# A change to a kernel

A Trainium2 kernel in Tile. Each change is traced through the code before it is run; then its result is given, and at the end why.

## The inputs

The reference program's inputs, by name, type and shape:

~~~text
x: float32 [4, 8, 512, 512]
L0_conv_Wq: float32 [512, 512]
L0_conv_bnq_g: float32 [512]
L0_conv_bnq_b: float32 [512]
L0_conv_bnq_m: float32 [512]
L0_conv_bnq_v: float32 [512]
L0_conv_Wk: float32 [512, 512]
L0_conv_bnk_g: float32 [512]
L0_conv_bnk_b: float32 [512]
L0_conv_bnk_m: float32 [512]
L0_conv_bnk_v: float32 [512]
L0_conv_Wv: float32 [512, 512]
L0_conv_bnv_g: float32 [512]
L0_conv_bnv_b: float32 [512]
L0_conv_bnv_m: float32 [512]
L0_conv_bnv_v: float32 [512]
L0_conv_Wp: float32 [512, 512]
L0_conv_bnp_g: float32 [512]
L0_conv_bnp_b: float32 [512]
L0_conv_bnp_m: float32 [512]
L0_conv_bnp_v: float32 [512]
L0_conv_bias_table: float32 [1023, 8]
L0_conv_gate_scale: float32 [512]
L0_conv_gate_shift: float32 [512]
L1_conv_w: float32 [8, 1, 13, 13]
L2_conv_weight: float32 [8, 8, 3, 3]
L2_conv_bias: float32 [8]
L3_conv_weight: float32 [8, 8, 3, 3]
L3_conv_bias: float32 [8]
~~~

## The kernel

This version passes the check below. Parts that the changes do not touch are left out, as marked.

~~~python
import math
from contextlib import ExitStack
import numpy as np
import concourse.bass as bass
import concourse.tile as tile
from concourse import bass_isa, mybir
from concourse._compat import with_exitstack
from concourse.masks import make_identity
F32 = mybir.dt.float32
BF16 = mybir.dt.bfloat16
F16 = mybir.dt.float16
F32R = mybir.dt.float32r
# ... lines 13 to 15 left out
PSUM = bass.MemoryType.PSUM
P = 128
T, B, N, D, H = 4, 8, 512, 512, 8
DH = D // H
NC = N // P
SQ = 32
G = 4
PAIR = B // G
EPS = 1e-5
MAX_Q = 127.0
ROUND = 12582912.0
K1, R1 = 13, 6
PH, NV = 4, D // 4
W1_IN, W1_OUT = 28, 16
W1_N = N // W1_OUT
X1_R, X1_U = N + 2 * R1, (D + 2 * R1) // PH
SHIFTS = 4
# ... lines 33 to 62 stand in the diff
    slide = np.zeros((K1, PH, W1_IN + W1_OUT - 1, PH), np.float32)
    for d in range(K1):
        slide[d, np.arange(PH), W1_OUT - 1 + d, np.arange(PH)] = 1
    eye = np.zeros((P // PH, PH, SHIFTS, W1_OUT, PH), np.float32)
# ... lines 67 to 79 stand in the diff
    x_in = i["x"]
    x1d = [[tc.dram_tile([X1_R, PH * X1_U], F32, name=f"x1_{t}_{b}") for b in range(B)] for t in range(T)]
    x2d = [tc.dram_tile([N * B, D], F32, name=f"x2_{t}") for t in range(T)]
    const = ctx.enter_context(tc.tile_pool(name="const", bufs=1))
    small = ctx.enter_context(tc.tile_pool(name="small", bufs=2))
    n_c = i["c128"].shape[1] - SHIFTS * M1
    c128 = const.tile([P, n_c], F32, name="c128")
    nc.gpsimd.dma_start(c128, i["c128"][:, :n_c])
    at = 0
    def part(n):
# ... lines 90 to 97 stand in the diff
    avg = const.tile([P, P], F32, name="avg")
    nc.vector.memset(avg, 1.0 / n_half)
    avg_quarter = const.tile([P, P], F32, name="avg_quarter")
    nc.vector.memset(avg_quarter, 0.5 / n_half)
    avg_same = const.tile([P, P], F32, name="avg_same")
    neg_half = const.tile([P, 4 * G], F32, name="neg_half")
    nc.vector.memset(neg_half, -0.5)
    def group_steps(stats, n_groups, n, mask, weights, psum, name, n_each=D // 2, bufs=2):
        mean, m2 = stats[:, :, :, 1], stats[:, :, :, 2]
        gs = [P, n_groups]
        buf = small.tile([P, n_groups, n], F32, tag="gbuf", name=f"gbuf_{name}")
        part_sum = small.tile(gs, F32, tag="gsum", name=f"gsum_{name}")
        m = small.tile(gs, F32, tag=f"gmean_{bufs}", name=f"gmean_{name}", bufs=bufs)
        r = small.tile(gs, F32, tag=f"grstd_{bufs}", name=f"grstd_{name}", bufs=bufs)
        masks = mask.unsqueeze(1).to_broadcast([P, n_groups, n]) if mask is not None else None
        def over_partitions(src):
            nc.vector.tensor_reduce(part_sum, src, AX.X, ALU.add)
            yield
            ps = psum.tile(gs, F32, tag="misc", name=f"gps_{name}")
            nc.tensor.matmul(ps, lhsT=weights, rhs=part_sum, start=True, stop=True)
            yield
            return ps
        if mask is None:
            nc.vector.tensor_copy(m, (yield from over_partitions(mean)))
        else:
            nc.vector.tensor_mul(buf, mean, masks)
            nc.vector.tensor_copy(m, (yield from over_partitions(buf)))
        nc.vector.tensor_sub(buf, mean, m.unsqueeze(2).to_broadcast([P, n_groups, n]))
        nc.vector.tensor_mul(buf, buf, buf)
        nc.vector.scalar_tensor_tensor(
            buf, m2, 1.0 / n_each, buf, op0=ALU.mult, op1=ALU.add
        )
        if mask is not None:
            nc.vector.tensor_mul(buf, buf, masks)
        nc.vector.tensor_scalar_add(r, (yield from over_partitions(buf)), EPS)
        nc.gpsimd.tensor_tensor(r, r, neg_half[:, :n_groups], op=ALU.pow)
        return m, r
    def group_stats(*args, **kwargs):
        steps = group_steps(*args, **kwargs)
        while True:
            try:
                next(steps)
            except StopIteration as end:
# ... lines 141 to 147 stand in the diff
        m, r = group_stats(
            st1[g].rearrange("p t b c k (h z) -> p t (b c k h) z", z=3), T, PAIR * NC * 4, None,
            avg_quarter, psum, f"x1_{g}", n_each=D // 4,
        )
        nc.vector.tensor_copy(r1[:, g, :], r)
# ... lines 153 to 158 stand in the diff
        )
    nc.vector.tensor_scalar_mul(avg_same, same, 1.0 / n_half)
# ... lines 161 to 177 stand in the diff
        layer1.group(0)
        for g in range(1, G):
            if g == 1:
                with ExitStack() as behind:
# ... lines 182 to 194 stand in the diff
):
    nc = tc.nc
    half_scale = 0.5 / math.sqrt(D)
    ps_mm = s.enter_context(tc.tile_pool(name="ps_mm", bufs=4, space=PSUM))
    ps_b = s.enter_context(tc.tile_pool(name="ps_b", bufs=2, space=PSUM))
    ps_1 = s.enter_context(tc.tile_pool(name="ps_1", bufs=1, space=PSUM))
    wpool = s.enter_context(tc.tile_pool(name="w0", bufs=1))
    n_x1 = W1_N * X1_U
    wv = shared.tile([P, NC * D], F32, tag="v", name="w_v")
    wkq = shared.tile([P, max(2 * NC * D, n_x1)], F32, tag="kq", name="w_kq")
    wT = {
        n: w.rearrange("p (c d) -> p c d", c=NC)
        for n, w in (("v", wv), ("k", wkq[:, : NC * D]), ("q", wkq[:, NC * D : 2 * NC * D]))
    }
    eye = shared.tile([K1_P, SHIFTS, M1], F32, name="eye")
    c_twice = {n: wpool.tile([P, D], F32, name=f"c2_{n}") for n in "vkp"}
    toep = [wpool.tile([P, H, NC * P + N - P], BF16, name=f"toep_{j}") for j in range(3)]
    wpT = [wpool.tile([P, NC, D], F32R, name=f"wp_{j}") for j in range(2)]
    cols = wpool.tile([P, len(COLS), NC], F32, name="cols")
    a_half = wpool.tile([P, 4, NC], F32, name="a_half")
    c_half = wpool.tile([P, 4, NC], F32, name="c_half")
    xp = s.enter_context(tc.tile_pool(name="x0", bufs=6))
    xqp = s.enter_context(tc.tile_pool(name="xq0", bufs=1))
    small0 = s.enter_context(tc.tile_pool(name="s0", bufs=4))
    x1p = s.enter_context(tc.tile_pool(name="x1p", bufs=2))
    state = s.enter_context(tc.tile_pool(name="state", bufs=1))
    work = s.enter_context(tc.tile_pool(name="work", bufs=1))
    def load_weights(n, engine):
        rows = i[f"wT_{n}"].rearrange("(q c a) e -> q a c e", c=NC, a=SQ)
        for q in range(P // SQ):
            engine.dma_start(wT[n][q * SQ : (q + 1) * SQ], rows[q])
    nc.scalar.dma_start(cols.rearrange("p a b -> p (a b)"), i["cols"])
    bn = cols[:, :16, :].rearrange("p (n s) c -> p n s c", s=4)
    def batch_norms():
        neg_half = wpool.tile([P, 4, NC], F32, name="nh0")
# ... lines 230 to 235 left out
        nc.vector.scalar_tensor_tensor(
            c, bn[:, :3, 2, :], -1.0, a_half[:, :3, :], op0=ALU.mult, op1=ALU.mult
        )
        op = nc.vector.scalar_tensor_tensor(
            c, bn[:, :3, 1, :], 0.5, c, op0=ALU.mult, op1=ALU.add
        )
        return op.ins
    def as_rows_of(cols):
        n = cols.shape[1]
        ps = ps_mm.tile([n, P], F32, tag="mm", name="ps_rows")
        nc.tensor.transpose(ps, cols, ident)
        rows = wpool.tile([4 * NC, P], F32, tag="rows", name="rows", bufs=2)
        nc.scalar.copy(rows[:n], ps)
        return rows[:n]
    def along_free(rows, j):
        n = rows.shape[0]
        ps = ps_mm.tile([P, D], F32, tag="mm", name="ps_free")
        for c in range(NC):
            at = NC * j + c
# ... lines 255 to 261 left out
    def prepare_in(n):
        j = "qkvp".index(n)
        scale = along_free(a_rows, j)
# ... lines 265 to 268 left out
    def split_bias():
        n_e = n_h // 3
        parts = tc.dram_tile([3, H * n_h], BF16, name="bias_parts")
        src = state.tile([3 * H, n_e], F32, tag="h_o", name="bias_table")
        nc.scalar.dma_start(src, bass.AP(i["table"].tensor, 0, [[n_e, 3 * H], [1, n_e]]))
        part = state.tile([3 * H, 3, n_e], BF16, tag="h_p", name="bias_part")
# ... lines 275 to 299 left out
    def prepare_out(wp32):
        gate_scale, gate_shift = cols[:, 16, :], cols[:, 17, :]
        shift = ps_1.tile([P, NC], F32, tag="misc", name="shift")
# ... lines 303 to 315 left out
        scale = work.tile([P, D], F32, tag="v", name="scale_p", bufs=3)
# ... lines 317 to 329 left out
    def load_x(b, t, name):
        got = []
        for c in range(NC):
            xt = xp.tile([P, D], F32, tag="x", name=f"{name}_{b}_{t}_{c}")
# ... lines 334 to 336 left out
    def load_quarters(b, t):
        xt = xqp.tile([P, N // SQ, P], F32, tag="xq", name=f"xq_{b}_{t}")
        rows = x_in[t, b].rearrange("(j s) (q f) -> q s j f", s=SQ, f=P)
# ... lines 340 to 342 left out
    def as_rows(xt):
        flat = xt.rearrange("p j f -> p (j f)")
# ... lines 345 to 372 left out
    def potential(ps, n, c, t):
        before = c_twice[n] if t == 0 else h_of[n][:, c, :]
# ... lines 375 to 395 left out
    def project_in(n, c, xn, got, t):
        ps = ps_mm.tile([P, D], F32, tag="mm", name="ps_in")
        cut = slice(c * P, (c + 1) * P)
        for k in range(NC):
            lhsT, rhs = (wT["q"][:, k, cut], xn[k]) if n == "q" else (xn[k][:, cut], wT[n][:, k, :])
            mm = nc.tensor.matmul(ps, lhsT=lhsT, rhs=rhs, start=k == 0, stop=k == NC - 1)
# ... lines 402 to 410 left out
        kv = ps_1.tile([P, NC, P], F32, tag="misc", name="ps_kv")
# ... lines 412 to 452 left out
    def project_out(so, c, xt, b, t):
        dst = x1d[t][b]
        last = D + 2 * R1 - 1
        ps = ps_mm.tile([P, D], F32, tag="mm", name="ps_out")
# ... lines 457 to 464 left out
        by_phase = xt.rearrange("p (v g) -> p g v", g=PH)
# ... lines 466 to 483 left out
        flat = x1.rearrange("p f u -> p (f u)")
        at = R1 + c * P
# ... lines 486 to 493 left out
    last = len(steps) - 1
    norms, xs, xns = {}, {}, {}
# ... lines 496 to 503 left out
    def transpose(n, k):
        if n <= last:
            b, t = steps[n]
            if k == 0:
                m, r = norms[b // PAIR, t]
                flat = xs[n].rearrange("p j f -> p (j f)")
# ... lines 510 to 513 left out
    def load(n):
        if n <= last:
            xs[n] = load_quarters(*steps[n])
# ... lines 517 to 521 left out
    def start_layer1():
        band = shared.tile([K1_P, W1_OUT, B, SHIFTS, PH], F32, tag="v", name="band1")
# ... lines 524 to 542 left out
    first = []
    h_of = {n: state.tile([P, NC, N], F32, tag=f"h_{n}", name=f"h_{n}") for n in "vkq"}
    for n in range(-1, last + 1):
# ... lines 546 to 564 left out
        for a, name in enumerate("vkq"):
            for c in range(NC):
                if n + 1 <= last:
                    did = project_in(name, c, xns[n + 1], spikes, steps[n + 1][1])
# ... lines 569 to 595 left out
def bands1(tc, i, band1d, w_sum, eye, psum, state):
    nc = tc.nc
    n_s = SHIFTS * PH
    n_w, n_p = K1 + 2 * (PH - 1), K1 * PH
    scratch = state.tile([P, 2 * P + B * n_w + PH * n_p + B], F32, tag="h_p", name="bands1")
    at = 0
    def part(n_part, n):
        nonlocal at
        at += n
        return scratch[:n_part, at - n : at]
    zeros, band = part(K1_P, P), part(n_p, P)
    w1 = part(K1, B * n_w).rearrange("k (c d) -> k c d", c=B)
    c13 = part(K1, PH * n_p).rearrange("k (f j) -> k f j", f=PH)
    rows = part(K1, B)
# ... lines 610 to 613 left out
    taps = w1[:, :, PH - 1 : PH - 1 + K1]
# ... lines 615 to 621 left out
    ps = psum.tile([n_p, P], F32, tag="mm", name="ps_band")
# ... lines 623 to 629 left out
    row = W1_OUT * P
# ... lines 631 to 636 left out
    ps = psum.tile([P, B], F32, tag="mm", name="ps_sum")
    nc.tensor.matmul(ps, lhsT=zeros[:K1, :], rhs=rows, start=True, stop=True)
    nc.vector.tensor_copy(w_sum, ps)
def load_image(nc, xt, src):
    row, n_half = PH * X1_U, W1_N // 2
# ... lines 642 to 649 left out
def image_bands(nc, bt, band, b, r, eye):
    for z in range(SHIFTS):
        split = [x.rearrange("p (r o) -> p r o", o=PH) for x in (bt[:, z, :], eye[:, z, :])]
# ... lines 653 to 655 left out
class Layer1:
    def __init__(
        self, s, tc, x1d, x2d, avg, group_steps, r1, mr1, st2, m2, r2, most, w_sum, head, ps_1, pool
    ):
        nc = tc.nc
        self.__dict__.update(
            nc=nc, x1d=x1d, x2d=x2d, avg=avg, group_steps=group_steps, r1=r1, mr1=mr1, st2=st2, m2=m2,
            r2=r2, most=most, ps_1=ps_1, w_sum=w_sum,
# ... lines 664 to 670 left out
    def image(self, g, b, t, off):
# ... lines 672 to 674 left out
        if (b, t) == (0, 0):
            xt, bt = self.head
        else:
            xt = self.xp.tile([K1_P, W1_N, X1_U], F32, tag="x", name=f"x1_{b}_{t}")
# ... lines 679 to 682 left out
        for a in range(n_half // N_PS1):
            ps = self.ps_c.tile([P, N_PS1 * NV], F32, tag="conv", name="ps_conv1")
            for z in range(SHIFTS):
                for q in range(2):
                    w0 = q * n_half + a * N_PS1
                    mm = nc.tensor.matmul(
# ... lines 689 to 695 left out
            at = b % PAIR
            nc.vector.bn_stats(self.st2[:, t, b, a, :], xo[:, a, :])
            for end, op in ((hi, ALU.max), (lo, ALU.min)):
                args = end[:, t, at, a : a + 1], xo[:, a, :], AX.X, op
                if (b, t, a) == (B - 1, T - 1, n_half // N_PS1 - 1):
                    self.last_ends.append(args)
                else:
                    op = nc.vector.tensor_reduce(*args)
        if (b, t) == (0, 0):
            self.started = mm.ins, op.ins
        dst = self.x2d[t]
        for q in range(2):
            for f in range(PH):
                engine = nc.gpsimd if f % 2 else nc.scalar
                engine.dma_start(
                    bass.AP(
                        dst.tensor, dst.offset + (q * n_half * W1_OUT * B + b) * D + f * NV,
                        [[B * D, W1_OUT], [W1_OUT * B * D, n_half], [1, NV]],
                    ),
                    xo[q * M1 + f : (q + 1) * M1 : PH, :, :].rearrange("p a (w v) -> p (a w) v", v=NV),
                )
    def group(self, g):
        nc = self.nc
        n_a = W1_N // 2 // N_PS1
        self.ends[g] = [
            self.bp.tile([P, T, PAIR, n_a], F32, tag=name, name=f"{name}_{g}") for name in ("hi", "lo")
        ]
        for b in range(g * PAIR, (g + 1) * PAIR):
            off = self.bp.tile([P, T], F32, tag="off", name=f"off_{b}")
            nc.vector.tensor_scalar(
                off, self.mr1[:, g, :], self.w_sum[:, b : b + 1], -1.0, op0=ALU.mult, op1=ALU.mult
            )
            for t in range(T):
                self.image(g, b, t, off)
                if g > 0 and b % PAIR == 0 and t == 0:
                    self.next_norm(g - 1)
    def next_norm(self, g):
        nc = self.nc
        n_a = W1_N // 2 // N_PS1
        steps = self.group_steps(
            self.st2[:, :, g * PAIR : (g + 1) * PAIR].rearrange(
                "p t b k (h z) -> p t (b k h) z", z=3
            ),
            T, PAIR * n_a * 2, None, self.avg, self.ps_1, f"x2_{g}",
        )
        while True:
            try:
                next(steps)
                if g == G - 1 and self.last_ends:
                    nc.vector.tensor_reduce(*self.last_ends.pop(0))
                next(steps)
            except StopIteration as end:
                m, r = end.value
                break
        nc.vector.tensor_copy(self.m2[:, :, g], m)
        nc.vector.tensor_copy(self.r2[:, :, g], r)
        every = [P, T, PAIR * n_a]
        hi, lo = (x.rearrange("p t b a -> p t (b a)") for x in self.ends.pop(g))
        nc.vector.tensor_sub(hi, hi, m.unsqueeze(2).to_broadcast(every))
        nc.vector.tensor_sub(lo, m.unsqueeze(2).to_broadcast(every), lo)
# ... lines 756 to 809 stand in the diff
    nc.vector.tensor_reduce(sw, wall, AX.X, ALU.max, apply_absolute_value=True)
    nc.vector.reciprocal(sw, sw)
    nc.vector.tensor_scalar_mul(sw, sw, MAX_Q)
# ... lines 813 to 859 stand in the diff
    ps_2 = s.enter_context(pool("ps_q", 3, space=PSUM))
    ps_3 = s.enter_context(pool("ps_r", 4, space=PSUM))
    wpool = s.enter_context(pool("w2", 2))
    one = wpool.tile([P, 1], F32, name="most_1")
    nc.vector.tensor_reduce(one, most, AX.X, ALU.max)
    ps = ps_1.tile([1, P], F32, tag="misc", name="ps_most")
    nc.tensor.transpose(ps, one, ident)
    top = wpool.tile([1, 1], F32, name="top")
    nc.vector.tensor_reduce(top, ps, AX.X, ALU.max)
    nc.vector.reciprocal(top, top)
    nc.vector.tensor_scalar_mul(top, top, MAX_Q)
    ones = wpool.tile([1, P], F32, name="ones_1")
    nc.vector.memset(ones, 1.0)
    ps = ps_1.tile([P, 1], F32, tag="misc", name="ps_top")
    nc.tensor.matmul(ps, lhsT=ones, rhs=top, start=True, stop=True)
    sx = wpool.tile([P, 1], F32, name="sx")
    nc.vector.tensor_copy(sx, ps)
    nc.vector.tensor_mul(w["inv"], sx, w["sw"])
    nc.vector.reciprocal(w["inv"], w["inv"])
    for mine, src in ((w["m"], m2), (w["r"], r2)):
        own = wpool.tile([P, T, G], F32, tag="own", name="own")
        nc.vector.tensor_mul(own, src, ind.unsqueeze(1).to_broadcast([P, T, G]))
        nc.vector.tensor_reduce(mine, own, AX.X, ALU.add)
    nc.vector.tensor_scalar_mul(w["r"], w["r"], sx)
# ... lines 884 to 988 stand in the diff
        ks = slice(ks.start, ks.stop, ks.step)
        total, squares = (w["sums"][t % 2][:, j, ks] for j in range(2))
        nc.vector.tensor_scalar_mul(total, total, 1.0 / D)
        for h in range(2):
            nc.vector.tensor_copy(st3[:, ks, 3 * h + 1], total)
        nc.vector.tensor_scalar(total, total, w["m"][:, t : t + 1], None, op0=ALU.subtract)
        nc.vector.tensor_mul(total, total, total)
        nc.vector.scalar_tensor_tensor(
            total, total, -1.0 * D, squares, op0=ALU.mult, op1=ALU.add
        )
        for h in range(2):
            nc.vector.tensor_scalar_mul(st3[:, ks, 3 * h + 2], total, 0.5)
# ... lines 1001 to 1096 stand in the diff
    a = {k: np.asarray(v) for k, v in inputs.items()}
    c128, c13, c24 = shape_constants()
    taps = (2, 1, 3, 0)
    arrays = {
        "x": a["x"],
        **{f"wT_{n}": a[f"L0_conv_W{n}"].T for n in "qkvp"},
        "cols": np.stack([a[n] for n in COLS]).reshape(len(COLS), NC, P).transpose(2, 0, 1).reshape(P, -1),
        "table": a["L0_conv_bias_table"].T,
        "w1": a["L1_conv_w"][:, 0].transpose(1, 0, 2).reshape(K1, B * K1),
        "w2": a["L2_conv_weight"].transpose(taps).reshape(3 * B, 3 * B),
        "w3": a["L3_conv_weight"].transpose(taps).reshape(3 * B, 3 * B),
        "b2": np.tile(a["L2_conv_bias"], W2_ROWS)[:, None],
        "b3": np.tile(a["L3_conv_bias"], W2_ROWS)[:, None],
        "c128": c128,
        "c13": c13,
        "c24": c24,
    }
    arrays = {k: np.ascontiguousarray(v) for k, v in arrays.items()}
    nc = bacc.Bacc("TRN2", target_bir_lowering=False, num_devices=1)
    aps = {
        k: nc.dram_tensor(f"in_{k}", v.shape, F32, kind="ExternalInput").ap()
        for k, v in arrays.items()
    }
    out = nc.dram_tensor("out_0", (T, B, N, D), F32, kind="ExternalOutput").ap()
    with tile.TileContext(nc) as tc:
        network(tc, aps, out)
    got = run_bass_kernel_spmd(nc, [{f"in_{k}": v for k, v in arrays.items()}], core_ids=[0])
    return got.results[0]["out_0"]
~~~

## The check

Each version is built for the chip and then run in the instruction-level simulator with its race detector on. The run must end, and the outputs must be finite and agree with the reference within bounds. A version can fail by a data race, a semaphore race, a deadlock, NaN or inf, wrong values, a read of memory that it has not written, or a refusal by the build. The simulator fills memory that was never written with NaN and refuses most reads of bytes that still belong to an earlier tile. Tile gives a tile its slot at its first write; tiles of one tag take their slots in the order in which the code first writes them, while other ready work may be reordered; a deadlock over slots is found when the kernel is built. The race detector takes semaphore waits and drains, with what follows from them, as order. Queue order serves between TensorE's matmuls and transposes, except in the row-tile case below; on another engine it does not order a compute instruction's write after an earlier compute instruction's read, whatever the distance. It also counts as data races, when nothing orders them, two engines on one PSUM bank and 32-partition quadrant, reads included; two matmuls from different row tiles of one tiling mode into one bank and quadrant; and two Pool instructions in which different Q7 cores both read or both write the same 16 partitions, the cores being counted from each operand's start partition. A wait on an engine's compute instruction covers its earlier compute instructions. Most reads of SBUF or PSUM bytes last written under another tensor's name are refused, padding included.

## Change 1, to the kernel above

~~~diff
--- before.py
+++ after.py
@@ -33,30 +33,18 @@
 K1_P, M1 = W1_IN * PH, W1_OUT * PH
 N_PS1 = 4
 W2_ROWS = 16
-W_IN, W_STEP, W_ALL = 8, 6, 85
-N_PAIRS = (W_ALL + 3) // 4
-W2_N = 2 * N_PAIRS - 1
-HALF = P // 2
+OCT, QUAD = 8, 4
+HALF, QP = P // 2, P // 4
+W2_N = N // W2_ROWS
+N_PREP = W2_N // 2 + 1
+N_3 = W2_N // 2 + 1
 LAG = 3
-RING = 23 + LAG
-def place(q):
-    p, c = divmod(q, 4)
-    return p, c // 2, (c % 2) ^ (c // 2)
-def windows(k):
-    p, j = divmod(k, 2)
-    every = [(a, 4 * p + 2 * j + (a ^ j)) for a in range(2)]
-    return [(a, q) for a, q in every if q < W_ALL]
-def valid(q):
-    return 0 if q == 0 else 1, W_IN if q == W_ALL - 1 else W_IN - 1
+RING = W2_N + 2 * LAG + 5
 BN = [f"L0_conv_bn{n}_{s}" for n in "qkvp" for s in "gbmv"]
 COLS = BN + ["L0_conv_gate_scale", "L0_conv_gate_shift"]
 def shape_constants():
     p = np.arange(P)
     block = (p[:, None] // DH == p[None, :] // DH).astype(np.float32)
-    mask2 = np.zeros((2, W_IN, B, W2_N, 2), np.float32)
-    for k in range(W2_N):
-        for a, q in windows(k):
-            mask2[a, slice(*valid(q)), :, k] = 1
     group = p % B // PAIR
     ind = (group[:, None] == np.arange(G)).astype(np.float32)
     same = (group[:, None] == group[None, :]).astype(np.float32)
@@ -67,13 +55,19 @@
     for o in range(W1_OUT):
         for f in range(PH):
             eye[o + R1, (f + R1) % PH, (f + R1) // PH, o, f] = 1
-    c128 = np.concatenate(
-        [block, same, ind, mask2.reshape(P, -1), eye.reshape(P, -1)], 1
-    )
-    c24 = np.zeros((3, B, 2 * W_IN + 1, B), np.float32)
-    for dy in range(3):
-        c24[dy, np.arange(B), W_IN - 1 + dy, np.arange(B)] = 1
-    return c128, slide.reshape(K1, -1), c24.reshape(3 * B, -1)
+    inside = (p // B != OCT - 1).astype(np.float32)[:, None]
+    c128 = np.concatenate([block, same, ind, inside, eye.reshape(P, -1)], 1)
+    def rows(n, first_out, slots):
+        into = np.zeros((3, B, 2, n, n, B), np.float32)
+        for o in range(n):
+            for k in range(2):
+                for i, row in enumerate(slots):
+                    dy = row + k * n - (o + first_out) + 1
+                    if 0 <= dy < 3:
+                        into[dy, np.arange(B), k, o, i, np.arange(B)] = 1
+        return into.reshape(3 * B, -1)
+    c24 = np.concatenate([rows(OCT, 0, [*range(OCT - 1), -1]), rows(QUAD, 1, range(QUAD))], 1)
+    return c128, slide.reshape(K1, -1), c24
 @with_exitstack
 def network(ctx: ExitStack, tc: tile.TileContext, i: dict, out: bass.AP):
     nc = tc.nc
@@ -90,8 +84,7 @@
         nonlocal at
         at += n
         return c128[:, at - n : at]
-    block, same, ind = part(P), part(P), part(G)
-    mask2 = part(W2_N * 2)
+    block, same, ind, inside = part(P), part(P), part(G), part(1)
     ident = const.tile([P, P], F32, name="ident")
     make_identity(nc, ident)
     n_half = PAIR * N * 2
@@ -141,7 +134,6 @@
                 return end.value
     r1 = const.tile([P, G, T], F32, name="r1")
     mr1 = const.tile([P, G, T], F32, name="mr1")
-    st1 = [const.tile([P, T, PAIR, NC, 2, 6], F32, name=f"st1_{g}") for g in range(G)]
     band1d = tc.dram_tile([K1_P, W1_OUT * B * SHIFTS * PH], F32, name="band1d")
     w_sum = const.tile([P, B], F32, name="w_sum")
     def norm1(g, psum):
@@ -153,6 +145,7 @@
         nc.vector.tensor_mul(mr1[:, g, :], m, r)
     first = ctx.enter_context(ExitStack())
     shared = first.enter_context(tc.tile_pool(name="shared", bufs=1))
+    st1 = [shared.tile([P, T, PAIR, NC, 2, 6], F32, name=f"st1_{g}") for g in range(G)]
     with ExitStack() as s:
         head = layer0(
             s, tc, i, x_in, x1d, ident, block, avg, group_stats, st1, norm1, band1d, r1, w_sum, shared
@@ -161,17 +154,19 @@
     def pool(name, bufs=1, **where):
         return tc.tile_pool(name=name, bufs=bufs, reuse_waits="tile", **where)
     late = ctx.enter_context(pool("late", side="right"))
-    st2 = late.tile([P, T, B, W1_N // 2 // N_PS1, 6], F32, name="st2")
     m2 = late.tile([P, T, G], F32, name="m2")
     r2 = late.tile([P, T, G], F32, name="r2")
     most = late.tile([P, G], F32, name="most")
     early = {
-        "x": ctx.enter_context(pool("x2", 9, side="right")),
+        "x": ctx.enter_context(pool("x2", 7, side="right")),
         "y": ctx.enter_context(pool("y2", 2, side="right")),
-        "o": ctx.enter_context(pool("o3", 10, side="right")),
+        "o": ctx.enter_context(pool("o3", 6, side="right")),
     }
     with ExitStack() as s:
         ps_1 = s.enter_context(pool("ps_2", space=PSUM))
+        st2 = s.enter_context(pool("st2")).tile(
+            [P, T, B, W1_N // 2 // N_PS1, 6], F32, name="st2"
+        )
         layer1 = Layer1(
             s, tc, x1d, x2d, avg, group_steps, r1, mr1, st2, m2, r2, most, w_sum, head, ps_1, pool
         )
@@ -182,13 +177,13 @@
                     for op in layer1.started:
                         behind.enter_context(tc.issue_after(op))
                     norm1(G - 1, ps_1)
-                    w23 = weights23(tc, i, late, early["y"], ps_1, ident)
+                    w23 = weights23(tc, i, late, early, ps_1, ident, inside)
             layer1.group(g)
         layer1.next_norm(G - 1)
     first.close()
     with ExitStack() as s:
         layers23(
-            s, tc, x2d, out, ident, ind, mask2, avg_same, group_steps, m2, r2, most, w23, early, pool
+            s, tc, x2d, out, ident, ind, avg_same, group_steps, m2, r2, most, w23, early, pool
         )
 def layer0(
     s, tc, i, x_in, x1d, ident, block, avg, group_stats, st1, norm1, band1d, r1, w_sum, shared
@@ -756,54 +751,52 @@
         nc.vector.tensor_tensor(hi, hi, lo, op=ALU.max)
         nc.vector.tensor_mul(hi, hi, r.unsqueeze(2).to_broadcast(every))
         nc.vector.tensor_reduce(self.most[:, g : g + 1], hi, AX.XY, ALU.max)
-def weights23(tc, i, pool, scratch, ps_1, ident):
+def weights23(tc, i, pool, early, ps_1, ident, inside):
     nc = tc.nc
     def col(name, n=1):
         return pool.tile([P, n], F32, name=name)
     n_taps = 3 * B
+    n2, n3 = 2 * OCT * HALF, 2 * QUAD * QP
     w = {}
-    parts = scratch.tile([P, 2, D], F32, tag="y", name="parts")
-    c24 = parts[:n_taps, 0, : i["c24"].shape[1]]
-    nc.scalar.dma_start(c24, i["c24"])
-    w2, w3, below = (parts[:n_taps, 1, j * n_taps : (j + 1) * n_taps] for j in range(3))
+    into = early["x"].tile([P, 2, D], F32, tag="x", name="into2")
+    into2 = into.rearrange("p n d -> p (n d)")[:n_taps, :n2]
+    nc.scalar.dma_start(into2, i["c24"][:, :n2])
+    parts = early["y"].tile([P, 2, D], F32, tag="y", name="parts")
+    into3 = parts[:n_taps, 0, :n3]
+    nc.scalar.dma_start(into3, i["c24"][:, n2 : n2 + n3])
+    w2, w3 = parts[:n_taps, 1, :n_taps], parts[:n_taps, 1, n_taps : 2 * n_taps + B]
     nc.scalar.dma_start(w2, i["w2"])
-    nc.scalar.dma_start(w3, i["w3"])
-    inner = parts[:, 1, P : P + 3 * HALF // 2].bitcast(BF16)
+    nc.scalar.dma_start(w3[:, :n_taps], i["w3"])
+    nc.vector.tensor_copy(w3[:, n_taps:], ident[:n_taps, B : 2 * B])
     w["b2"], b3 = col("b2"), col("b3")
     nc.scalar.dma_start(w["b2"], i["b2"])
     nc.scalar.dma_start(b3, i["b3"])
     w["b23"] = col("b23")
     nc.vector.tensor_add(w["b23"], w["b2"], b3)
-    def banded(taps, band, name, firsts):
-        for b, first in enumerate(firsts):
-            ps = ps_1.tile([P, W_IN, n_taps], F32, tag="misc", name=f"ps_{name}")
-            for row in range(W_IN):
-                at = (W_IN - first - row) * B
-                for a in range(2):
+    def banded(into, taps, n, band, name):
+        size, n_c = n * B, taps.shape[1]
+        for k in range(2):
+            ps = ps_1.tile([P, n, n_c], F32, tag="misc", name=f"ps_{name}")
+            for o in range(n):
+                at = (k * n + o) * size
+                for g in range(P // size):
                     nc.tensor.matmul(
-                        ps[a * HALF : (a + 1) * HALF, row, :], lhsT=c24[:, at : at + HALF],
+                        ps[g * size : (g + 1) * size, o, :], lhsT=into[:, at : at + size],
                         rhs=taps, start=True, stop=True,
                     )
-            for dx in range(3):
+            for x in range(n_c // B):
                 nc.vector.tensor_copy(
-                    band[:, b, dx, :].rearrange("p (r c) -> p r c", c=B),
-                    ps[:, :, dx * B : (dx + 1) * B],
-                )
-        return band
-    band3 = pool.tile([P, 2, 3, HALF], F32, name="band3")
-    w["band3"] = banded(w3, band3, "band3", (-1, 1))
-    w["sum3"] = pool.tile([P, 2, HALF], F32, name="sum3")
+                    band[:, k, x, :].rearrange("p (o c) -> p o c", c=B),
+                    ps[:, :, x * B : (x + 1) * B],
+                )
+    band3 = pool.tile([P, 2, 4, QP], F32, name="band3")
+    banded(into3, w3, QUAD, band3, "band3")
+    w["band3"] = band3[:, :, :3, :]
+    w["sum3"] = pool.tile([P, 2, QP], F32, name="sum3")
     nc.vector.tensor_add(w["sum3"], band3[:, :, 0, :], band3[:, :, 1, :])
     nc.vector.tensor_add(w["sum3"], w["sum3"], band3[:, :, 2, :])
-    w["eye3"] = pool.tile([P, 2, 3, HALF], F32, name="eye3")
-    nc.vector.memset(w["eye3"], 0.0)
-    nc.vector.tensor_add(
-        w["eye3"][:, 0, 1, B:], ident[:, : HALF - B], ident[:, HALF : P - B]
-    )
-    nc.vector.tensor_add(
-        w["eye3"][:, 1, 1, : HALF - B], ident[:, B:HALF], ident[:, HALF + B :]
-    )
-    wall = scratch.tile([P, 2, D], F32, tag="y", name="wall")
+    w["eye3"] = band3[:, :, 3, :]
+    wall = early["y"].tile([P, 2, D], F32, tag="y", name="wall")
     wall = wall.rearrange("p n d -> p (n d)")[:, : n_taps * n_taps]
     nc.scalar.dma_start(wall, bass.AP(i["w2"].tensor, 0, [[0, P], [1, n_taps * n_taps]]))
     w["sw"] = sw = col("sw")
@@ -813,47 +806,20 @@
     nc.vector.tensor_scalar_mul(w2, w2, sw[:n_taps])
     nc.vector.tensor_scalar(w2, w2, MAX_Q, -MAX_Q, op0=ALU.min, op1=ALU.max)
     nc.vector.tensor_scalar(w2, w2, ROUND, ROUND, op0=ALU.add, op1=ALU.subtract)
-    w["band2"] = band2 = pool.tile([P, 2, 3, P], BF16, name="band2")
-    nc.gpsimd.memset(band2, 0.0)
-    inner = banded(w2, inner.rearrange("p (b x m) -> p b x m", b=1, x=3), "inner2", (0,))
-    nc.vector.tensor_copy(below, w2)
-    nc.vector.memset(below[: 2 * B, :], 0.0)
-    ps = ps_1.tile([P, 2, n_taps], F32, tag="misc", name="ps_outer2")
-    for a in range(2):
-        half = slice(a * HALF, (a + 1) * HALF)
-        at = (W_IN - W_STEP) * B
-        nc.tensor.matmul(
-            ps[half, 0, :], lhsT=c24[:B, at : at + HALF], rhs=w2[:B, :], start=True, stop=True
-        )
-        at = (W_STEP + 1) * B
-        nc.tensor.matmul(
-            ps[half, 1, :], lhsT=c24[:, at : at + HALF], rhs=below, start=True, stop=True
-        )
-    for a in range(2):
-        half = slice(a * HALF, (a + 1) * HALF)
-        nc.vector.tensor_copy(
-            band2[half, :, :, half],
-            inner[half, 0, :, :].unsqueeze(1).to_broadcast([HALF, 2, 3, HALF]),
-        )
-        for j in range(2):
-            at = (1 - a) * HALF + (0 if j == a else HALF - B)
-            nc.vector.tensor_copy(
-                band2[half, j, :, at : at + B],
-                ps[half, 0 if j == a else 1, :].rearrange("p (x c) -> p x c", c=B),
-            )
+    w["band2"] = band2 = pool.tile([P, 3, 3, HALF], BF16, name="band2")
+    banded(into2, w2, OCT, band2, "band2")
+    nc.vector.tensor_scalar_mul(band2[:, 2], band2[:, 0], inside)
     w["xq"] = [pool.tile([P, 2, PH + 2, NV], BF16, name=f"xq_{j}") for j in range(3)]
     for xq in w["xq"]:
         nc.gpsimd.memset(xq, 0.0)
     w["st3"] = [pool.tile([P, W2_N, 6], F32, name=f"st3_{j}") for j in range(2)]
-    for st3 in w["st3"]:
-        nc.gpsimd.memset(st3, 0.0)
     w["sums"] = [pool.tile([P, 2, W2_N], F32, name=f"sums_{j}") for j in range(2)]
     w["inv"] = col("inv")
     w["m"], w["r"] = col("m_own", T), col("r_own", T)
     w["mr"] = col("mr_own", T)
     return w
 def layers23(
-    s, tc, x2d, out, ident, ind, mask2, avg_same, group_steps, m2, r2, most, w, early, pool
+    s, tc, x2d, out, ident, ind, avg_same, group_steps, m2, r2, most, w, early, pool
 ):
     nc = tc.nc
     ps_1 = s.enter_context(pool("ps_3", space=PSUM))
@@ -884,105 +850,135 @@
     nc.vector.scalar_tensor_tensor(
         w["mr"], w["m"], -1.0, w["r"], op0=ALU.mult, op1=ALU.mult
     )
-    x3 = s.enter_context(pool("x3")).tile([P, 2 * RING, D + 2], F32, name="x3")
-    def by_phase(x):
-        return x.rearrange("p (g v) -> p g v", g=PH)
-    def tiles(p):
-        return [k for k in (2 * p, 2 * p + 1) if k < W2_N]
-    def slot(t, p):
-        return 2 * ((t * N_PAIRS + p) % RING)
+    x3 = s.enter_context(pool("x3")).tile([P, RING, PH + 2, NV], F32, name="x3")
+    free, slots, edged = list(range(RING)), {}, set()
     ahead, ready = {}, {}
+    def rows_of(t, row, n, n_p):
+        src = x2d[t]
+        return bass.AP(
+            src.tensor, src.offset + row * B * D, [[D, n_p], [W2_ROWS * B * D, n], [1, D]]
+        )
     def load(t, p):
         ahead[t, p] = xt = early["x"].tile([P, 2, D], F32, tag="x", name=f"x2_{t}_{p}")
-        src = x2d[t]
-        first, second = (dict(windows(k)) for k in (2 * p, 2 * p + 1))
-        for a, q in first.items():
-            n = 2 if a in second else 1
-            step = second[a] - q if n == 2 else 1
+        first = 2 * p * W2_ROWS
+        if p == N_PREP - 1:
+            nc.sync.dma_start(xt[HALF - B : HALF, :1, :], rows_of(t, first - 1, 1, B))
+            return
+        if p == 0:
+            nc.gpsimd.memset(xt[QP:HALF, 0, :], 0.0)
+        for a in range(2):
+            end = (a + 1) * HALF
             nc.sync.dma_start(
-                xt[a * HALF : (a + 1) * HALF, :n, :],
-                bass.AP(
-                    src.tensor, src.offset + q * W_STEP * B * D,
-                    [[D, HALF], [step * W_STEP * B * D, n], [1, D]],
-                ),
+                xt[a * HALF : end - B, :, :], rows_of(t, first + a * OCT, 2, HALF - B)
             )
-    def tiles_apart(t, p, n):
-        return [slice(j, j + 1) for j in range(n)] if (t, p) == (0, 0) else [slice(0, n)]
+            j = 1 if p == 0 and a == 0 else 0
+            nc.sync.dma_start(
+                xt[end - B : end, j:, :],
+                rows_of(t, first + a * OCT - 1 + j * W2_ROWS, 2 - j, B),
+            )
+    def part_of(p):
+        return (slice(QP, HALF), slice(0, 1)) if p == N_PREP - 1 else (slice(0, P), slice(0, 2))
+    def tiles_apart(t, p):
+        tiles = part_of(p)[1]
+        return [slice(j, j + 1) for j in range(2)] if (t, p) == (0, 0) else [tiles]
     def normalise(t, p):
-        n, n_p = len(tiles(p)), HALF * len(windows(tiles(p)[-1]))
-        x = ahead.pop((t, p))[:n_p, :n, :]
+        own = part_of(p)[0]
+        x = ahead.pop((t, p))
         y = early["y"].tile([P, 2, D], F32, tag="y", name="y2")
-        for j in tiles_apart(t, p, n):
+        for j in tiles_apart(t, p):
             op = nc.scalar.activation(
-                y[:n_p, j, :], x[:, j, :], AF.Identity, bias=w["mr"][:n_p, t : t + 1],
-                scale=w["r"][:n_p, t : t + 1],
+                y[own, j, :], x[own, j, :], AF.Identity, bias=w["mr"][own, t : t + 1],
+                scale=w["r"][own, t : t + 1],
             )
-        ready[t, p] = x, y[:n_p, :n, :]
+        if p < N_PREP - 1:
+            for a in range(2):
+                end = (a + 1) * HALF
+                nc.scalar.dma_start(
+                    x[end - B : end, :, :],
+                    rows_of(t, 2 * p * W2_ROWS + (a + 1) * OCT - 1, 2, B),
+                )
+        ready[t, p] = x, y
         return op.ins
     def quantise(t, p):
         x, y = ready[t, p]
-        n_p, n, _ = y.shape
-        xq = w["xq"][(t * N_PAIRS + p) % 3][:n_p, :n]
-        for j in tiles_apart(t, p, n):
+        own, n = part_of(p)
+        xq = w["xq"][(t * N_PREP + p) % 3]
+        if p == N_PREP - 1:
+            nc.gpsimd.memset(xq[:QP, 0], 0.0)
+        for j in tiles_apart(t, p):
             op = nc.vector.tensor_scalar(
-                xq[:, j, 1 : PH + 1, :].rearrange("p n g v -> p n (g v)"), y[:, j, :], ROUND, ROUND,
-                op0=ALU.add, op1=ALU.subtract,
+                xq[own, j, 1 : PH + 1, :].rearrange("p n g v -> p n (g v)"), y[own, j, :], ROUND,
+                ROUND, op0=ALU.add, op1=ALU.subtract,
             )
-        nc.gpsimd.tensor_copy(xq[:, :, 0, 1:], xq[:, :, PH, : NV - 1])
-        nc.gpsimd.tensor_copy(xq[:, :, PH + 1, : NV - 1], xq[:, :, 1, 1:])
+        nc.gpsimd.tensor_copy(xq[own, n, 0, 1:], xq[own, n, PH, : NV - 1])
+        nc.gpsimd.tensor_copy(xq[own, n, PH + 1, : NV - 1], xq[own, n, 1, 1:])
         ready[t, p] = x, xq
         return op.ins
     def by_sums(t):
-        return range(0 if t == 0 else 1, W2_N - 1, 1 if t == 0 else 2)
+        return range(0 if t == 0 else 1, W2_N, 1 if t == 0 else 2)
+    def token(size):
+        ps = ps_1.tile([P, 1], F32, tag="misc", name="token")
+        own = w["band2"][:size, 0, 0, :]
+        return nc.tensor.matmul(
+            ps[:size, :], lhsT=own[:, :size], rhs=own[:, :1], start=True, stop=True
+        ).ins
+    def products2(ps, t, k, dx, last):
+        halves = [slice(a * HALF, (a + 1) * HALF) for a in range(2)]
+        for a, half in enumerate(halves):
+            kind, j, b = 0, k, a
+            if last:
+                kind, j, b = 1, k + a, 1 - a
+            elif k == 0 and a == 0:
+                kind = 2
+            xq = ready[t, j // 2][1]
+            mm = nc.tensor.matmul(
+                ps[half, :], lhsT=w["band2"][halves[b], kind, dx, :],
+                rhs=xq[halves[b], j % 2, dx : dx + PH, :],
+                start=dx == 0 and not last, stop=dx == 2 and last, skip_group_check=True,
+            )
+        return mm
+    open2 = {}
     def layer2(t, p):
-        ks = tiles(p)
-        n_p = HALF * len(windows(ks[-1]))
-        x, xq = ready.pop((t, p))
-        s0 = slot(t, p)
+        for k in (2 * p, 2 * p + 1) if p < N_PREP - 1 else (W2_N,):
+            if k < W2_N:
+                open2[k] = ps_2.tile([P, D], F32, tag="conv2", name="ps_conv2")
+            for dx in range(3):
+                if k < W2_N:
+                    mm = products2(open2[k], t, k, dx, False)
+                if k > 0:
+                    if dx == 0:
+                        token(HALF)
+                    mm = products2(open2[k - 1], t, k - 1, dx, True)
+            token(HALF)
+            if k > 0:
+                evict2(t, k - 1, open2.pop(k - 1))
+        if p > 0:
+            del ready[t, p - 1]
+        if p == N_PREP - 1:
+            del ready[t, p]
+        return mm.ins
+    def evict2(t, k, ps):
+        x = ready[t, k // 2][0][:, k % 2, :]
+        slots[t, k] = free.pop(0)
+        own = x3[:, slots[t, k], :, :]
         st3 = w["st3"][t % 2]
-        for j, k in enumerate(ks):
-            ps = ps_2.tile([P, D], F32, tag="conv2", name="ps_conv2")
-            for dx in range(3):
-                mm = nc.tensor.matmul(
-                    ps[:n_p, :], lhsT=w["band2"][:n_p, j, dx, :n_p],
-                    rhs=xq[:, j, dx : dx + PH, :], start=dx == 0, stop=dx == 2,
-                )
-            own = x3[:n_p, s0 + j, 1 : D + 1]
-            sums = w["sums"][t % 2][:, :, k : k + 1]
-            summed = k in by_sums(t)
-            done["DVE"] = nc.vector.scalar_tensor_tensor(
-                own.rearrange("p (v g) -> p g v", g=PH), by_phase(ps[:n_p, :]), w["inv"][:n_p],
-                by_phase(x[:, j, :]), op0=ALU.mult, op1=ALU.add,
-                accum_out=sums[:, 0, :] if summed else None,
+        inner = own[:, 1 : PH + 1, :].rearrange("p g v -> p (g v)")
+        sums = w["sums"][t % 2][:, :, k : k + 1]
+        summed = k in by_sums(t)
+        done["DVE"] = nc.vector.scalar_tensor_tensor(
+            inner, ps, w["inv"], x, op0=ALU.mult, op1=ALU.add,
+            accum_out=sums[:, 0, :] if summed else None,
+        ).ins
+        if summed:
+            square = wpool.tile([P, D], BF16, tag="square", name="square")
+            done["ACT"] = nc.scalar.activation(
+                square, inner, AF.Square, bias=w["m"][:, t : t + 1], scale=-1.0,
+                accum_out=sums[:, 1, :],
             ).ins
-            if summed:
-                square = wpool.tile([P, D], BF16, tag="square", name="square")
-                done["ACT"] = nc.scalar.activation(
-                    square, own, AF.Square, bias=w["m"][:, t : t + 1], scale=-1.0,
-                    accum_out=sums[:, 1, :],
-                ).ins
-            else:
-                done["DVE"] = nc.vector.bn_stats(st3[:n_p, k, :], own).ins
-        return mm.ins
-    pairs = x3[:, :, 1 : D + 1].rearrange("p (n j) d -> p n j d", j=2)
-    def halos(t, p0, p1):
-        for c in (0, 2):
-            first = max(p0, 1) if c == 0 else p0
-            n = min(p1, (W_ALL - c + 3) // 4) - first
-            _, j, a = place(c)
-            before, j_b, a_b = place(c + 3)
-            for q0, q1, n_q in split(t, first, n, before - 1):
-                here = pairs[a * HALF : (a + 1) * HALF, q0 : q0 + n_q, j, :]
-                there = pairs[a_b * HALF : (a_b + 1) * HALF, q1 : q1 + n_q, j_b, :]
-                end = (W_IN - 1) * B
-                yield here[:B], there[W_STEP * B : (W_STEP + 1) * B]
-                yield there[end : end + B], here[B : 2 * B]
-    def split(t, p, n, back):
-        while n > 0:
-            q0, q1 = slot(t, p) // 2, slot(t, p + back) // 2
-            now = min(n, RING - q0, RING - q1)
-            yield q0, q1, now
-            n, p = n - now, p + now
+        else:
+            done["DVE"] = nc.vector.bn_stats(st3[:, k, :], inner).ins
+        nc.gpsimd.tensor_copy(own[:, 0, 1:], own[:, PH, : NV - 1])
+        nc.gpsimd.tensor_copy(own[:, PH + 1, : NV - 1], own[:, 1, 1:])
     def norm3(t):
         st3 = w["st3"][t % 2]
         ks = by_sums(t)
@@ -1001,96 +997,143 @@
         st3 = st3.rearrange("p k (h z) -> p (k h) z", z=3)
         nc.vector.tensor_scalar_add(st3[:, :, 1], st3[:, :, 1], w["b2"])
         m, r = yield from group_steps(
-            st3.unsqueeze(1), 1, W2_N * 2, mask2, avg_same, ps_1, f"x3_{t}"
+            st3.unsqueeze(1), 1, W2_N * 2, None, avg_same, ps_1, f"x3_{t}"
         )
         zero = wpool.tile([P, 1], F32, tag="zero", name="zero")
         nc.vector.tensor_sub(zero, m, w["b2"])
-        band = wpool.tile([P, 2, 3, HALF], F32, tag="band", name="band_t")
-        nc.vector.scalar_tensor_tensor(
-            band, w["band3"], r, w["eye3"], op0=ALU.mult, op1=ALU.add
-        )
+        band = wpool.tile([P, 2, 3, QP], F32, tag="band", name="band_t")
+        nc.vector.tensor_scalar_mul(band, w["band3"], r)
+        nc.vector.tensor_add(band[:, :, 1, :], band[:, :, 1, :], w["eye3"])
         scaled = wpool.tile([P, 1], F32, tag="scaled", name="scaled")
         nc.vector.tensor_mul(scaled, zero, r)
         yield
+        pad = wpool.tile([P, PH + 2, NV], F32, tag="pad", name="pad")
+        nc.gpsimd.tensor_copy(
+            pad.rearrange("p g v -> p (g v)"), zero.to_broadcast([P, (PH + 2) * NV])
+        )
         ps = ps_1.tile([P, 1], F32, tag="misc", name="ps_const")
-        for a in range(2):
-            half = slice(a * HALF, (a + 1) * HALF)
-            nc.tensor.matmul(
-                ps[half, :], lhsT=w["sum3"][half, a, :], rhs=scaled[half, :], start=True, stop=True
-            )
+        for g in range(P // QP):
+            own = slice(g * QP, (g + 1) * QP)
+            for k in range(2):
+                nc.tensor.matmul(
+                    ps[own, :], lhsT=w["sum3"][own, k, :], rhs=scaled[own, :],
+                    start=k == 0, stop=k == 1,
+                )
         const = wpool.tile([P, 1], F32, tag="const", name="const")
         nc.vector.tensor_sub(const, w["b23"], ps)
-        norms[t] = zero, band, const
+        norms[t] = zero, band, const, pad
         yield
-    def layer3(t, p, zero, band, const):
-        ks = tiles(p)
-        s0 = slot(t, p)
-        n_p = HALF * len(windows(ks[-1]))
-        edge = x3[:n_p, s0 : s0 + len(ks), 0 : D + 2 : D + 1]
-        nc.gpsimd.tensor_copy(edge, zero[:n_p].unsqueeze(2).to_broadcast([n_p, len(ks), 2]))
-        ps = [ps_3.tile([P, D], F32, tag="conv3", name="ps_conv3") for _ in ks]
+    def banks3(i):
+        got, first_low = [], QUAD * (N_3 - 2) + 2
+        if i < N_3 - 1:
+            first = QUAD * (i - 1) + 2
+            got.append([(q, c) for c, q in enumerate(range(first, first + QUAD)) if q >= -1])
+        k = N_3 - 2 + i
+        got.append([(QUAD * k + c, c) for c in range(QUAD) if QUAD * k + c >= first_low])
+        return got
+    def quad_of(t, q):
+        k, g = divmod(q, QUAD)
+        if 0 <= k < W2_N:
+            return x3[g * QP : (g + 1) * QP, slots[t, k]], g
+        return norms[t][3][g * QP : (g + 1) * QP], g
+    def edge(t, i):
+        zero = norms[t][0]
+        for quads in banks3(i):
+            for q, _ in quads:
+                for k in (q // QUAD, (q + 1) // QUAD):
+                    if 0 <= k < W2_N and (t, k) not in edged:
+                        edged.add((t, k))
+                        flat = x3[:, slots[t, k]].rearrange("p g v -> p (g v)")
+                        n = (PH + 2) * NV
+                        nc.gpsimd.tensor_copy(flat[:, 0 : n : n - 1], zero.to_broadcast([P, 2]))
+    def products3(banks, n, dx, last):
+        t, i = divmod(n, N_3)
+        band = norms[t][1]
+        for ps, quads in zip(banks, banks3(i)):
+            for q, c in quads:
+                src, g = quad_of(t, q + last)
+                mm = nc.tensor.matmul(
+                    ps[c * QP : (c + 1) * QP, :],
+                    lhsT=band[g * QP : (g + 1) * QP, int(last), dx, :],
+                    rhs=src[:, dx : dx + PH, :],
+                    start=dx == 0 and not last, stop=dx == 2 and last, skip_group_check=True,
+                )
+        return mm
+    open3 = {}
+    def layer3(n):
+        t, i = divmod(n, N_3)
+        if n < T * N_3:
+            if i == 0:
+                edge(t, 0)
+            if i + 1 < N_3:
+                edge(t, i + 1)
+            open3[n] = [
+                ps_3.tile([P, D], F32, tag="conv3", name="ps_conv3") for _ in banks3(i)
+            ]
         for dx in range(3):
-            for j, k in enumerate(ks):
-                for a, q in windows(k):
-                    half = slice(a * HALF, (a + 1) * HALF)
-                    b = 1 if q == W_ALL - 1 else a ^ j
-                    mm = nc.tensor.matmul(
-                        ps[j][b * HALF : (b + 1) * HALF, :], lhsT=band[half, b, dx, :],
-                        rhs=x3[half, s0 + j, dx : dx + D],
-                        start=dx == 0, stop=dx == 2,
-                    )
-        for j, k in enumerate(ks):
-            q = 4 * p + 2 * j
-            used = slice(HALF if q == W_ALL - 1 else 0, P)
+            if n < T * N_3:
+                mm = products3(open3[n], n, dx, False)
+            if n > 0:
+                if dx == 0:
+                    token(QP)
+                mm = products3(open3[n - 1], n - 1, dx, True)
+        token(QP)
+        if n > 0:
+            evict3(*divmod(n - 1, N_3), open3.pop(n - 1))
+        return mm.ins
+    def evict3(t, i, banks):
+        const = norms[t][2]
+        for ps, quads in zip(banks, banks3(i)):
             o = early["o"].tile([P, D], F32, tag="o", name="o3")
-            nc.scalar.activation(o[used], ps[j][used], AF.Identity, bias=const[used])
-            row, n = q * W_STEP + 1, 2 * W_STEP
-            at = 2 * B
-            if q == 0:
-                row, n, at = row - 1, n + 1, at - B
-            if q == W_ALL - 1:
-                n, at = W_STEP + 1, HALF
+            begin = quads[0][1] * QP
+            cuts = [(0, P)] if begin == 0 else [(begin, HALF), (HALF, P)] if begin < HALF else [(HALF, P)]
+            for a, b in cuts:
+                nc.scalar.activation(
+                    o[a:b].rearrange("p (v g) -> p v g", g=PH),
+                    ps[a:b].rearrange("p (g v) -> p v g", g=PH), AF.Identity, bias=const[a:b],
+                )
+            row = QUAD * quads[0][0] + 1
+            first = max(row, 0)
+            n = min(QUAD * quads[-1][0] + 1 + QUAD, N) - first
+            at = begin + (first - row) * B
             nc.sync.dma_start(
-                out[t, :, row : row + n, :].rearrange("c r w -> r c w"), o[at : at + n * B, :]
+                out[t, :, first : first + n, :].rearrange("c r w -> r c w"), o[at : at + n * B, :]
             )
-        return mm.ins
-    n_chunk = N_PAIRS // 2
-    copies, at_once = [], 0
-    n_all = T * N_PAIRS
+        middle = N_3 - 2
+        done_with = [middle + i] if i > 0 else []
+        if 0 < i <= middle:
+            done_with.append(i - 1)
+        if i == middle:
+            done_with.append(middle)
+        free.extend(slots.pop((t, k)) for k in done_with)
+    n_all = T * N_PREP
     norms, norm, done, behind = {}, iter(()), {}, ()
-    for n in range(n_all + N_PAIRS + LAG):
-        if n < n_all:
-            for m in range(6) if n == 0 else [n + 5]:
-                if m < n_all:
-                    load(*divmod(m, N_PAIRS))
-            with ExitStack() as order:
-                for op in done.values():
-                    order.enter_context(tc.issue_after(op))
-                for m in range(3) if n == 0 else [n + 2]:
+    with tc.manual_schedule(engines={mybir.EngineType.PE}):
+        for n in range(n_all + N_3 + LAG + 1):
+            if n < n_all:
+                for m in range(6) if n == 0 else [n + 5]:
                     if m < n_all:
-                        first = normalise(*divmod(m, N_PAIRS))
-                for m in range(2) if n == 0 else [n + 1]:
-                    if m < n_all:
-                        then = quantise(*divmod(m, N_PAIRS))
-            with ExitStack() as order:
-                for op in (first, then, *behind):
-                    order.enter_context(tc.issue_after(op))
-                did = layer2(*divmod(n, N_PAIRS))
-        next(norm, None)
-        if n_chunk < n <= n_all + 3 and n % n_chunk == 3:
-            t, p = divmod(n - 3 - n_chunk, N_PAIRS)
-            copies = list(halos(t, p, p + n_chunk))
-            at_once = -(-len(copies) // (n_chunk - 2))
-        for _ in range(min(at_once, len(copies))):
-            engine = nc.sync if n < N_PAIRS else nc.gpsimd
-            engine.dma_start(*copies.pop(0))
-        if n >= N_PAIRS + LAG:
-            t, p = divmod(n - N_PAIRS - LAG, N_PAIRS)
-            with tc.issue_after(did):
-                behind = (layer3(t, p, *norms[t]),)
-        if n < n_all and n % N_PAIRS == N_PAIRS - 1:
-            norm = norm3(n // N_PAIRS)
-        next(norm, None)
+                        load(*divmod(m, N_PREP))
+                with ExitStack() as order:
+                    for op in done.values():
+                        order.enter_context(tc.issue_after(op))
+                    for m in range(3) if n == 0 else [n + 2]:
+                        if m < n_all:
+                            first = normalise(*divmod(m, N_PREP))
+                    for m in range(2) if n == 0 else [n + 1]:
+                        if m < n_all:
+                            then = quantise(*divmod(m, N_PREP))
+                with ExitStack() as order:
+                    for op in (first, then, *behind):
+                        order.enter_context(tc.issue_after(op))
+                    did = layer2(*divmod(n, N_PREP))
+            next(norm, None)
+            if n >= N_3 + LAG:
+                with tc.issue_after(did):
+                    behind = (layer3(n - N_3 - LAG),)
+            if n < n_all and n % N_PREP == N_PREP - 1:
+                norm = norm3(n // N_PREP)
+            next(norm, None)
 def kernel(**inputs):
     import concourse.bacc as bacc
     from concourse.bass_utils import run_bass_kernel_spmd
~~~

### Trace

1. The diff, hunk by hunk.
- Constants: OCT=8, QUAD=4, HALF=64, QP=32, W2_N=32, N_PREP=N_3=17, RING=43.
- shape_constants: `mask2` goes, `inside` (1 column) comes; `c24` becomes [24, 1024+256].
- `st1` moves to `shared`, `st2` to its own pool; pools x2, o3 shrink to 7, 6 slots.
- weights23: `into2` (tag "x"), `into3`, new `banded` into ps_1 "misc"; band3 [P,2,4,32], band2 [P,3,3,64]; the st3 memsets go.
- layers23: x3 [P,43,6,128] with a `free` list; new load, normalise (with a reload DMA), quantise; `token`; products2 and products3 into ps_2 and ps_3 by row tiles; edge, evict3; halos go.
- Main loop under `tc.manual_schedule` for PE.

2. c24 and `banded`. into2 is 24×1024, the flat tile holds 2·512: fits. into3 is 256 of 512. `w3` spans columns 24 to 56; the DMA fills 24, the `ident[:24, 8:16]` copy fills 8. band2: ps is 8·24·4=768 B, writes band2[:, 0:2]; `band2[:, 2]` follows from `band2[:, 0]`. band3: n_c=32, x=0..3 fills all four. All these matmuls have K=24 from partition 0, one row tile. Every read has a writer.

3. load. For p=0: a=0 writes 0:56 (both tiles) and 56:64 for j=1 only (row 15). xt[56:64, 0] comes from `memset(xt[QP:HALF, 0, :])`, traced before the DMAs. a=1 takes rows 8.. and row 7/23. p=15: first=480, a=1, tile 1 covers rows 504 to 510. p=16: row 511 into xt[56:64, 0] only.

4. normalise for p=16. `part_of` gives `slice(QP, HALF)`, tile 0, so the activation reads `x[32:64, 0, :]`. Who wrote x[32:56, 0] under the name x2_t_16? load(t,16) does `nc.sync.dma_start(xt[HALF - B : HALF, :1, :], ...)` and returns; the memset of `xt[QP:HALF]` stands below the return and under `p == 0`. Partitions 32 to 55 of that tile are never written. Tag "x" has 7 slots: into2 is allocation 0, loads m=0..16 are allocations 1..17, so the slot of m=16 has held two earlier tiles, whose loads wrote partitions 32:56. The read meets bytes of an earlier tile, which the simulator refuses. It comes at n=14 (`normalise` of m=n+2=16), on every schedule.

5. What runs before n=14: slots of tag "x". At n=0 loads 0..5 take six slots; into2 holds one until banded2 ends, long before. x of pair p is last read in evict2 of k=2p+1, run in layer2(p+1). At n=1, load 6 takes the seventh slot. At n=2, load 7 needs the slot of pair 0, released after layer2(1), traced earlier. It sits on the sync queue, and layer2(1) needs loads 0 and 1, through `issue_after` also loads 2 and 3, and the scalar-queue reloads, all traced earlier. No cycle.

6. xq ring of 3. quantise(n+1) is traced before layer2(n). layer2(n) reads xq of pair n and, for k−1=2n−1 with last, a=0: j=2n−1, pair n−1; a=1: j=2n. So pairs n−1, n, n+1 are live: three distinct indices mod 3. Columns xq[:, :, 0, 0] and [.., 5, 127] stay at the memset zero. For p=16 `memset(xq[:QP, 0])` and the quantise cover 0:64, which is all that j=32, b=0 reads.

7. Row tiles in layer2. open2[k] not last: a=0 writes ps[0:64] from row tile 0, a=1 writes ps[64:128] from row tile 64: different quadrants. With last, b=1−a: ps[0:64] from row tile 64. So one bank and quadrant gets writes from both row tiles. Bank k gets non-last matmuls in trip k, last matmuls in trip k+1. Between them: `token(HALF)` at the end of trip k (row tile 0, K=64), and `token(HALF)` at dx=0 of trip k+1. Successive tokens write the same one-slot "misc" tile, so the second is a write after write on a reallocated slot. The Trainium skill, TensorE: Matmul & The Clock Gate, states that matmuls complete in program order, but the check takes no queue order between matmuls from different row tiles of one tiling mode into one bank and quadrant. Does a semaphore wait arise between the tokens? That rests on what Tile emits when a tile takes a slot of its tag again, which the printed lines do not show. If the second token waits on the first, that wait covers the earlier matmuls, and the later last matmuls follow it in the queue. For k=0 to 1: token at the end of trip 0, then non-last dx=0 of k=1, token, last matmuls into bank 0: the pattern holds. If no wait arises, a race appears at n=0. This stays possible, not shown.

8. Written-bits in ps_2. `start` at dx=0 non-last clears bits for quadrants 0-1 (a=0) and 2-3 (a=1) separately; the Trainium skill, PSUM — Partial Sum Buffer, gives the zero region as bank × written quadrants, so neither half clears the other. Tokens use the ps_1 bank. Slots: open2[k] and open2[k−1] live, plus one being evicted, in 3 bufs. Banks: 1+3+4=8.

9. Values in layer2. Slots are rows 0..6 and −1; kind 0 covers input rows −1..6, kind 1 maps slot i to row i+8−... with slot 7 at −1+8=7 and slot 0 at 8. The other half's slot 7 holds row 7 of this octet, slot 0 row 8: correct. kind 2 zeroes `p // B == 7` for the top edge. The reload in normalise puts row 7 of each octet into partitions 56:64 for the residual, after the activation's read; Tile tracks that on x.

10. norm3 begins at n=16, after step 4's read. `ps_const` groups sit in different quadrants from matching row tiles, M=32. st3 entries: t=0 all 32 come from sums, written at columns 1, 2, 4, 5; columns 0 and 3 lose the memset, but only `[:, :, 1]` and index 2 of each triple are read. `pad` is a Pool copy from `zero`, same partitions. edge writes flat[0] and flat[767], the two cells evict2's copies leave out.

11. layer3 starts at n=20. banks3(0): q=−1,0,1 at c=1..3, and k=15, q≥62: c=2,3. evict3 cuts begin at 32 or 64: legal starts. x3 is 43·768·4=132,096 B against 52·514·4=106,912 B before, +25 KiB; the x2 and o3 cuts give back 8+8 KiB, st1 (4×768 B... 4·2·4·2·6·4=1,536 B each) and st2 leave as well, `pad` adds 6 KiB. Net growth is about 10 KiB; the pools before are left out, so the total cannot be formed. The `free` list: layer2 runs 20 pairs ahead, about 2·20=40 tiles evicted by n=20 and frees begin at n=22 with two each (i=1): before these frees, evicted tiles are 32 for t=0 plus layer2(0..5) of t=1, 11, total 43. It fits exactly, and each later trip frees two and takes two.

12. Weighing. The read of x[32:56, 0] in normalise for p=16 is certain on every schedule, at n=14 of t=0. Ahead of it stand only possibles: a build refusal for space, or a row-tile race in layer2 if the tokens carry no wait. The forecast is a refused read of bytes that still belong to an earlier tile.

Verdict before the run: it reads memory that it has not written, or goes out of bounds (chance of passing: 7 in 100).

### Result

The version read memory that it had not written, or went out of bounds.

~~~text
RuntimeError: Attempt to read data for sbuf tensor x2_0_16_17390 (id: 1698) accessed memory that's potentially conflicting with
  - x2_0_9_16998 (line 862, id: 1670)
~~~

## Trying a fix

Step 4 found this fault. The tensor `x2_0_16_17390` is the tile of t=0, p=16, and `x2_0_9_16998` is the load seven allocations earlier in the same slot. The repair must give partitions 32 to 55 a finite writer before `normalise`.

~~~diff
--- before.py
+++ after.py
@@ -862,9 +862,9 @@
         ahead[t, p] = xt = early["x"].tile([P, 2, D], F32, tag="x", name=f"x2_{t}_{p}")
         first = 2 * p * W2_ROWS
+        if p in (0, N_PREP - 1):
+            nc.gpsimd.memset(xt[QP:HALF, 0, :], 0.0)
         if p == N_PREP - 1:
             nc.sync.dma_start(xt[HALF - B : HALF, :1, :], rows_of(t, first - 1, 1, B))
             return
-        if p == 0:
-            nc.gpsimd.memset(xt[QP:HALF, 0, :], 0.0)
         for a in range(2):
             end = (a + 1) * HALF
~~~

The memset fills all of `x[32:64, 0]`, and the DMA then puts row 511 into partitions 56 to 63. Slots 4 to 6 meet zero weights in kind 1, so finite values suffice. No space is added. The memset waits for a slot whose last reader was traced earlier, so no cycle is seen. The run may now reach a hidden fault: the row-tile order that the tokens must supply, or something in layer 3. That risk is moderate. Chance of passing: 76 in 100.

The patched version passed the check.

The pass confirms that the memset closes the refused read, and no second fault appeared; the patch was not run on a chip. Every partition that `normalise` reads now has a writer under its own tile's name. The patch only quiets the check: the bytes that it clears met zero weights before, so the outputs do not change. It gives up little: one more Pool memset for each t, and the row 511 load now waits for it. The rest of the change stands.

## Why change 1 failed

The check refuses most reads of bytes last written under another tensor's name, whatever weights they meet later. Before the change each load filled whole halves of `HALF` partitions, and `normalise` read just those through `[:n_p, :n, :]`. On a chip the stale data is finite and meets zero weights in kind 1, while slot 0, whose weight is not zero, is cleared by `nc.gpsimd.memset(xq[:QP, 0], 0.0)`.

On a chip. Only the checker objects to this; by the code and the pages no harm to the result on a chip follows (not run).

The trace in hindsight. Step 4 decided it, with the real cause. Step 11 is right in "st1 ... and st2 leave as well": `shared` closes at `first.close()` before `layers23`, so st1 (4×1,536 B) leaves, and st2 (3,072 B) goes when the `Layer1` stack closes. Its "Net growth is about 10 KiB" is false: its own terms give 25,184 − 16,384 − 6,144 − 3,072 + 6,144 = 5,728 B. Its "frees begin at n=22 with two each (i=1)" holds for i=1 to 14; at i=15 three tiles are freed, at i=16 one, at i=0 none, so "each later trip frees two" is false. Step 7 rested on unprinted builder behaviour; the patched version keeps the tokens and passed, so no race was reported there. Step 9 names only partitions 56:64 for the reload; it writes 120:128 too. The doubts over space and the `free` list are settled: the version built.

To carry over. When a load has a special edge case that returns early, compare the partitions it writes with the range that later instructions read for that same index. For most reads in this check every partition of the range, whether or not it was widened to a quadrant start, needs a writer under the new tile's name; on a chip it matters only where the stale value can reach a result.
